# A change to a kernel

A Trainium2 kernel in Tile for eight cores. Each change is traced through the code before it is run; then its result is given, and at the end why.

## The inputs

From the reference program:

~~~python
kernel_name = 'mk_adaln_d2_jaxref_r8_0a9a56'
~~~

The reference program's inputs, by name, type and shape, before any split over the cores:

~~~text
L0_attn_x: bfloat16 [4, 512, 128]
L0_attn_Wqkv: bfloat16 [384, 128]
L0_attn_Wout: bfloat16 [128, 128]
L0_attn_bout: bfloat16 [128]
L0_ffn_rms_w: bfloat16 [128]
L0_ffn_gate_w: bfloat16 [8, 128]
L0_ffn_W1: bfloat16 [8, 128, 512]
L0_ffn_b1: bfloat16 [8, 512]
L0_ffn_W2: bfloat16 [8, 512, 128]
L0_ffn_b2: bfloat16 [8, 128]
L0_c: bfloat16 [4, 128]
L0_wmod: bfloat16 [128, 768]
L1_attn_past_states: bfloat16 [2, 1, 256, 128]
L1_attn_Wq: bfloat16 [128, 128]
L1_attn_bq: bfloat16 [128]
L1_attn_Wk: bfloat16 [128, 128]
L1_attn_bk: bfloat16 [128]
L1_attn_Wv: bfloat16 [128, 128]
L1_attn_bv: bfloat16 [128]
L1_attn_Wo: bfloat16 [128, 128]
L1_attn_bo: bfloat16 [128]
L1_attn_Wrq: bfloat16 [128, 128]
L1_attn_brq: bfloat16 [128]
L1_attn_Wrk: bfloat16 [128, 128]
L1_attn_brk: bfloat16 [128]
L1_attn_Wrv: bfloat16 [128, 128]
L1_attn_brv: bfloat16 [128]
L1_attn_Wg: bfloat16 [256, 128]
L1_attn_bg: bfloat16 [128]
L1_ffn_Wg: bfloat16 [128, 8]
L1_ffn_W1: bfloat16 [8, 128, 512]
L1_ffn_W3: bfloat16 [8, 128, 512]
L1_ffn_W2: bfloat16 [8, 512, 128]
L1_c: bfloat16 [4, 128]
L1_wmod: bfloat16 [128, 768]
~~~

## The kernel

This version passes the check below.

~~~python
import contextlib
import numpy as np
import concourse.bass as bass
import concourse.tile as tile
from concourse import mybir
from concourse.libnrt import (
    PhysicalAddress,
    get_dma_mask_from_physical,
    logical_to_physical_core_id,
)
F32 = mybir.dt.float32
BF = mybir.dt.bfloat16
FH = mybir.dt.float16
ALU = mybir.AluOpType
ACTF = mybir.ActivationFunctionType
AX = mybir.AxisListType
SCALE = 8.0 ** -0.5
NEG = -1.0e30
def input_shard_spec():
    b = ("core_a", "core_b")
    return {
        "L0_attn_x": (b, None, None),
        "L0_c": (b, None),
        "L1_c": (b, None),
    }
def _tables():
    cols = {}
    parts = []
    off = 0
    def add(name, a):
        nonlocal off
        a = np.asarray(a, np.float32)
        cols[name] = (off, a.shape[1])
        parts.append(a)
        off += a.shape[1]
    p = np.arange(128)
    r = p % 32
    add("ident", np.eye(128))
    add("sgq", -1.0 * ((r >= 8) & (r < 16))[:, None])
    sk = -1.0 * ((r >= 16) & (r < 24))
    add("sgk", np.stack([sk + (r == 24), sk + (r == 25)], 1))
    add("hm", np.stack([p // 32 == j for j in range(4)], 1))
    add("aug", np.stack([r == 24, r == 25], 1))
    add("e0", np.broadcast_to(p[:, None] == 0, (128, 128)))
    add("iota8", np.broadcast_to(np.arange(8), (128, 8)))
    mk = np.zeros((2, 128, 64), np.float32)
    mq = np.zeros((2, 128, 256), np.float32)
    for c in range(2):
        a = np.arange(64)
        mk[c] = np.where(p[:, None] <= 2 * a[None] + c, 0.0, NEG)
        mq[c] = np.where(np.arange(256)[None] <= 2 * p[:, None] + c, 0.0, NEG)
    common = np.concatenate(parts, 1)
    return common, cols, np.concatenate([mk, mq], 2)
def kernel(tc, ins, outs):
    nc = tc.nc
    out = outs[0]
    V, S, G, T = nc.vector, nc.scalar, nc.gpsimd, nc.tensor
    common, cols, percore = _tables()
    groups = [list(range(8))]
    NCOM = common.shape[1]
    com_d = nc.inline_tensor(common, name="com_tab")
    per_d = nc.inline_tensor(percore, name="per_tab")
    pid = nc.partition_id()
    par = pid % 2
    st = contextlib.ExitStack()
    with st:
        wp = st.enter_context(tc.sbuf_pool(name="w", bufs=1))
        sp = st.enter_context(tc.sbuf_pool(name="s", bufs=2))
        pmx = st.enter_context(tc.psum_pool(name="pmx", bufs=3))
        pex = st.enter_context(tc.psum_pool(name="pex", bufs=2))
        po = st.enter_context(tc.psum_pool(name="po", bufs=1))
        pm = st.enter_context(tc.psum_pool(name="pm", bufs=2))
        def bmx():
            return pmx.tile([128, 512], F32, name="mx")
        def bex():
            return pex.tile([128, 512], F32, name="ex")
        def misc(dt=F32):
            return pm.tile([128, 512 if dt == F32 else 1024], dt, name="misc")
        x0 = ins["L0_attn_x"]
        SY = nc.sync
        def load(name, shape, ap, eng=None, dt=BF):
            t = wp.tile(shape, dt, name=name)
            (eng or SY).dma_start(out=t[:], in_=ap)
            return t
        def col(name, v, eng=None):
            return load(name, [128, 1], v.rearrange("(d o) -> d o", o=1), eng)
        xf = load("xf", [128, 4, 128], x0[0].rearrange("(t p) d -> p t d", p=128))
        com = load("com", [128, NCOM], com_d[:, :], S, F32)
        c0 = load("c0", [128, 1], ins["L0_c"].rearrange("o k -> k o"))
        wqkv = load("wqkv", [128, 3, 128], ins["L0_attn_Wqkv"].rearrange("(s e) d -> e s d", s=3), S)
        wmod0 = load("wmod0", [128, 768], ins["L0_wmod"][:, :])
        per = load("per", [128, 320], per_d[bass.ds(par, 1)].rearrange("o p f -> (o p) f"), G, F32)
        xo = load("xo", [128, 2, 128], x0[0].rearrange("(b a c) d -> a c b d", c=2, b=2)[:, bass.ds(par, 1)].rearrange("a c b d -> a (c b) d"), G)
        wout = load("wout", [128, 128], ins["L0_attn_Wout"][:, :])
        gatew = load("gatew", [8, 128], ins["L0_ffn_gate_w"][:, :])
        bout_bc = load("bout_bc", [128, 128], ins["L0_attn_bout"].rearrange("(o d) -> o d", o=1).to_broadcast([128, 128]))
        rmsw = col("rmsw", ins["L0_ffn_rms_w"])
        past = load("past", [128, 4, 128], ins["L1_attn_past_states"].rearrange("q b (t p) d -> p (q b t) d", p=128))
        wl = {}
        c1 = load("c1", [128, 1], ins["L1_c"].rearrange("o k -> k o"))
        wmod1 = load("wmod1", [128, 768], ins["L1_wmod"][:, :])
        for n in ("Wrk", "Wrv", "Wq", "Wk", "Wv", "Wo", "Wrq"):
            wl[n] = load("l1" + n, [128, 128], ins["L1_attn_" + n][:, :])
        wg2 = load("wg2", [128, 2, 128], ins["L1_attn_Wg"].rearrange("(s d) e -> d s e", s=2))
        bl = {}
        for n in ("bv", "bo", "brv", "bg"):
            bl[n] = col("l1" + n, ins["L1_attn_" + n])
        wgate1 = load("wgate1", [128, 8], ins["L1_ffn_Wg"][:, :])
        b1p = wp.tile([128, 512], BF, name="b1p")
        b2p = wp.tile([128, 1024], BF, name="b2p")
        biasq = wp.tile([128, 2, 512], BF, name="biasq")
        mh = wp.tile([128, 8], F32, name="mh")
        G.memset(mh[:], -0.5)
        mpl_s, mpl_r, mpad = [], [], []
        for blk in range(2):
            a = wp.tile([128, 4, 4, 32], FH, name=f"mpls{blk}")
            V.memset(a[:], 0.0)
            mpl_s.append(a)
            a = wp.tile([128, 4, 4, 32], FH, name=f"mplr{blk}")
            V.memset(a[:], 0.0)
            mpl_r.append(a)
            a = wp.tile([128, 128], FH, name=f"mpad{blk}")
            V.memset(a[:], 0.0)
            mpad.append(a)
        pts = []
        for i in range(8):
            t = wp.tile([128, 512], FH, name=f"pt{i}")
            if i < 4:
                G.memset(t[:].rearrange("p (a k) -> p a k", a=2)[:, :, 0:64], 0.0)
            else:
                G.memset(t[:, 0:64], 0.0)
            pts.append(t)
        pt_n = [0]
        def next_pt(kind):
            pt_n[0] += 1
            return pts[pt_n[0] % 4 + 4 * kind] if kind < 2 else pts[pt_n[0] % 8]
        va0 = wp.tile([128, 4, 16, 17], FH, name="va0")
        var = wp.tile([128, 4, 16, 17], FH, name="var")
        va1 = wp.tile([128, 4, 16, 17], FH, name="va1")
        for a in (va0, var, va1):
            V.memset(a[:, :, :, 16:17], 1.0)
        V.memset(b1p[:], 0.0)
        V.memset(b2p[:], 0.0)
        V.memset(biasq[:], 0.0)
        w1 = load("w1", [128, 8, 512], ins["L0_ffn_W1"].rearrange("e d f -> d e f"))
        w2 = load("w2", [128, 8, 4, 128], ins["L0_ffn_W2"].rearrange("e (f c) d -> f e c d", c=4))
        SY.dma_start(out=b1p[0:8, :], in_=ins["L0_ffn_b1"][:, :])
        SY.dma_start(out=b2p[0:1, :], in_=ins["L0_ffn_b2"].rearrange("(o e) d -> o (e d)", o=1))
        for i, n in enumerate(("bq", "brq")):
            for r in range(3):
                SY.dma_start(out=biasq[0:1, i].rearrange("p (h z) -> p h z", z=32)[:, :, 8 * r:8 * r + 8],
                             in_=ins["L1_attn_" + n].rearrange("(o h e) -> o h e", o=1, e=8))
        f1 = load("f1", [128, 8, 512], ins["L1_ffn_W1"].rearrange("e d f -> d e f"))
        def tab(name):
            o, n = cols[name]
            return com[:, o:o + n]
        hT1 = wp.tile([128, 2, 2, 128], FH, name="hT1")
        hTp = wp.tile([128, 2, 2, 128], FH, name="hTp")
        every = wp.tile([128, 8, 256], BF, name="every")
        V.memset(every[:], 0.0)
        cc = st.enter_context(tc.collective(replica_groups=groups, shared_outs=[hTp[:], every[:]], sems=3))
        sem_x = cc.sems[0:2]
        sem_g = cc.sems[2]
        idf = tab("ident")
        idb = wp.tile([128, 128], BF, name="idb")
        V.tensor_copy(idb[:], idf)
        sgq, sgk, aug, iota8, hm = tab("sgq"), tab("sgk"), tab("aug"), tab("iota8"), tab("hm")
        acopy = lambda o, i: S.activation(o, i, ACTF.Copy)
        idh = wp.tile([128, 128], FH, name="idh")
        acopy(idh[:], idf)
        mkb = wp.tile([128, 64], BF, name="mkb")
        mqb = wp.tile([128, 256], BF, name="mqb")
        e0 = wp.tile([128, 128], BF, name="e0")
        def rstd(ms_ap, n, eps, nm):
            v = sp.tile([128, n], F32, name=f"v{n}{nm}")
            V.tensor_scalar(v[:], ms_ap, eps, None, ALU.add)
            r = sp.tile([128, n], F32, name=f"r{n}{nm}")
            G.tensor_tensor(r[:], v[:], mh[:, 0:n], ALU.pow)
            return r
        def stats(aps, nm):
            n = len(aps)
            bs = sp.tile([128, n, 6], F32, name=f"bs{n}{nm}")
            mv = sp.tile([128, n, 2], F32, name=f"mv{n}{nm}")
            for i, a in enumerate(aps):
                V.bn_stats(bs[:, i], a)
                V.bn_aggr(mv[:, i], bs[:, i])
            return mv
        def lnorm(dst_list, aps, nm):
            mv = stats(aps, nm)
            r = rstd(mv[:, :, 1], len(aps), 1e-5, nm)
            for i, a in enumerate(aps):
                V.tensor_scalar(dst_list[i], a, mv[:, i, 0:1], r[:, i:i + 1], ALU.subtract, ALU.mult)
        zf = wp.tile([128, 4, 128], F32, name="zf")
        lnorm([zf[:, i] for i in range(4)], [xf[:, i] for i in range(4)], "a")
        def mods(ct, wm, nm):
            sg = sp.tile([128, 1], F32, name="sg")
            S.activation(sg[:], ct[:], ACTF.Tanh, scale=0.5)
            sc = sp.tile([128, 1], F32, name="sc")
            hc = sp.tile([128, 1], F32, name="hc")
            V.tensor_scalar(hc[:], ct[:], 0.5, None, ALU.mult)
            V.scalar_tensor_tensor(sc[:], sg[:], 1.0, hc[:], ALU.add, ALU.mult)
            s3 = wp.tile([128, 3], BF, name="s3" + nm)
            rs = sp.tile([128, 1], F32, name="rs_")
            V.tensor_copy(s3[:, 0:1], sc[:])
            V.tensor_tensor(rs[:], sc[:], s3[:, 0:1], ALU.subtract)
            V.tensor_copy(s3[:, 1:2], rs[:])
            V.tensor_tensor(s3[:, 2:3], rs[:], s3[:, 1:2], ALU.subtract)
            ps = misc()
            for s in range(6):
                for k in range(3):
                    T.matmul(ps[:, s:s + 1], wm[:, s * 128:(s + 1) * 128], s3[:, k:k + 1], start=(k == 0), stop=(k == 2))
            mt = wp.tile([128, 6], F32, name="mt" + nm)
            V.tensor_copy(mt[:], ps[:, 0:6])
            V.tensor_scalar(mt[:, 1:2], mt[:, 1:2], 1.0, None, ALU.add)
            V.tensor_scalar(mt[:, 4:5], mt[:, 4:5], 1.0, None, ALU.add)
            mr = wp.tile([128, 4, 128], F32, name="mr" + nm)
            ps = misc()
            for k in range(3):
                T.matmul(ps[:, 0:512], s3[:, k:k + 1].to_broadcast([128, 128]), wm[:, 256:768], start=(k == 0), stop=(k == 2))
            S.activation(mr[:].rearrange("p s d -> p (s d)"), ps[:], ACTF.Copy)
            V.tensor_scalar(mr[:, 2], mr[:, 2], 1.0, None, ALU.add)
            def clampg(g, n):
                a = sp.tile([128, n], F32, name=f"cga{n}")
                b = sp.tile([128, n], F32, name=f"cgb{n}")
                V.tensor_scalar(b[:], g, -0.25, None, ALU.min)
                V.scalar_tensor_tensor(a[:], g, 0.25, b[:], ALU.max, ALU.subtract)
                V.scalar_tensor_tensor(a[:], g, 0.0, a[:], ALU.is_ge, ALU.mult)
                V.tensor_tensor(g, a[:], b[:], ALU.add)
            clampg(mr[:, 0], 128)
            clampg(mr[:, 3], 128)
            clampg(mt[:, 2:3], 1)
            return mt, mr
        mt0, mr0 = mods(c0, wmod0, "0")
        def replicate(name, src, eng):
            t = wp.tile([128, 4, 4, 32], BF, name=name)
            G.memset(t[:, :, :, 24:32], 0.0)
            for r in range(3):
                eng(t[:, :, :, 8 * r:8 * r + 8], src.rearrange("p (g j e) -> p g j e", g=4, j=4))
            return t
        def trps(src, n=128):
            ps = misc(BF)
            T.transpose(ps[:, 0:n], src, idb[0:n, 0:n])
            return ps[:, 0:n]
        wq0 = replicate("wq0", trps(wqkv[:, 0]), acopy)
        wk0 = replicate("wk0", trps(wqkv[:, 1]), acopy)
        wv0 = wp.tile([128, 128], BF, name="wv0")
        acopy(wv0[:], trps(wqkv[:, 2]))
        woutT = wp.tile([128, 128], F32, name="woutT")
        acopy(woutT[:], trps(wout[:]))
        gwT = wp.tile([128, 8], F32, name="gwT")
        acopy(gwT[:], trps(gatew[:], 8))
        gcopy = lambda o, i: G.tensor_copy(o, i)
        gcopy(mqb[:], per[:, 64:320])
        gcopy(mkb[:], per[:, 0:64])
        gcopy(e0[:], tab("e0"))
        b2x = b2p
        G.tensor_scalar(b2x[:], b2p[:], 2.0, None, ALU.mult)
        wrk1 = replicate("wrk1", wl["Wrk"][:], gcopy)
        wk1 = replicate("wk1", wl["Wk"][:], gcopy)
        wq1 = replicate("wq1", wl["Wq"][:], gcopy)
        wrq1 = replicate("wrq1", wl["Wrq"][:], gcopy)
        wo1 = wp.tile([128, 128], F32, name="wo1")
        gcopy(wo1[:], wl["Wo"][:])
        wgt = wp.tile([128, 8], F32, name="wgt")
        gcopy(wgt[:], wgate1[:])
        def ksplit(dst, ps, p):
            n = ps.shape[1]
            t = sp.tile([128, 512], FH, name="kst")
            S.activation(t[:, 0:n], ps, ACTF.Identity, bias=aug[:, p:p + 1])
            V.scalar_tensor_tensor(dst, t[:, 0:n], sgk[:, p:p + 1], ps, ALU.mult, ALU.add)
        def vsplit(va, kb, n, ps):
            v = ps.rearrange("p (k h e) -> p k h e", k=n, h=16)
            for k in range(n):
                S.activation(va[:, kb + k, :, 0:8], v[:, k], ACTF.Copy)
                V.tensor_tensor(va[:, kb + k, :, 8:16], v[:, k], va[:, kb + k, :, 0:8], ALU.subtract)
        def qsplit(ps):
            t = sp.tile([128, 512], FH, name="qst")
            S.activation(t[:], ps, ACTF.Copy)
            q = sp.tile([128, 4, 128], FH, name="qs")
            V.scalar_tensor_tensor(q[:].rearrange("p g q -> p (g q)"), t[:], sgq[:, 0:1], ps, ALU.mult, ALU.add)
            return q
        def attn_max(key, st_, kz, P, causal, blk):
            qs = st_["q"]
            mpl = (mpl_s if P == 1 else mpl_r)[blk]
            cq = sp.tile([128, 4, 128], FH, name="cq")
            st_["cq"] = cq
            small = causal and blk == 0
            for un in range(8 if small else 16):
                b = bmx()
                if small:
                    for i in range(2):
                        h = 2 * un + i
                        T.matmul(b[:, 256 * i:256 * i + 256], idb[:], mqb[:], start=True, stop=False)
                        T.matmul(b[:, 256 * i:256 * i + 256], qs[:, h // 4], kz[:, h, 0:256], start=False, stop=True)
                    h0, n = 2 * un, 2
                else:
                    h0, n = un, 1
                    if causal:
                        T.matmul(b[:, 256:512], idb[:], mqb[:], start=True, stop=False)
                        T.matmul(b[:, 256:512], qs[:, h0 // 4], kz[:, h0, 256:512], start=False, stop=True)
                        T.matmul(b[:, 0:256], qs[:, h0 // 4], kz[:, h0, 0:256], start=True, stop=True)
                    else:
                        T.matmul(b[:], qs[:, h0 // 4], kz[:, h0], start=True, stop=True)
                g, j = h0 // 4, h0 % 4
                if P == 2:
                    V.tensor_reduce(mpl[:, g, j, 24:26], b[:].rearrange("p (q t) -> p q t", q=2), AX.X, ALU.max, negate=True)
                else:
                    V.tensor_reduce(mpl[:, g, j:j + n, 24], b[:].rearrange("p (a t) -> p a t", a=n), AX.X, ALU.max, negate=True)
                if (h0 + n) % 8 == 0:
                    mps = misc()
                    for i, k in enumerate((g - 1, g)):
                        T.matmul(mps[:, i * 128:(i + 1) * 128], mpl[:, k].rearrange("p j z -> p (j z)"), idh[:], start=True, stop=True)
                    V.tensor_tensor(cq[:, g - 1:g + 1], mps[:, 0:256].rearrange("p (g q) -> p g q", q=128), qs[:, g - 1:g + 1], ALU.add)
                yield
        def attn_exp(key, st_, kz, va, P, causal, blk):
            cq = st_["cq"]
            t1 = sp.tile([128, 2, 2, 16, 8], F32, name="t1")[:, 0:P]
            small = causal and blk == 0
            kind = (0 if small else 1) if causal else 2
            for p in range(P):
                ot = po.tile([128, 512], F32, name="o")
                o = ot[:, 0:272].rearrange("p (h e) -> p h e", h=16)
                pend = []
                for un in range(8 if small or P == 2 else 16):
                    if small:
                        pcs = [(256 * i + 128 * s, 2 * un + i, 1 - s, 64 * (1 - s)) for i in range(2) for s in range(2)]
                    elif causal:
                        pcs = [(128 * s, un, 3 - s, 64 * (s == 0)) for s in range(4)]
                    elif P == 2:
                        pcs = [(256 * i + 128 * s, 2 * un + i, 2 * p + s, 0) for i in range(2) for s in range(2)]
                    else:
                        pcs = [(128 * s, un, s, 0) for s in range(4)]
                    b = bex()
                    for c_, h, kb, q0 in pcs:
                        diag = causal and kb >= (0 if small else 2)
                        T.matmul(b[:, c_ + q0:c_ + 128], kz[:, h, kb * 128:(kb + 1) * 128], cq[:, h // 4, q0:128], start=True, stop=not diag)
                        if diag:
                            T.matmul(b[:, c_ + q0:c_ + q0 + 64], idb[:], mkb[:], start=False, stop=True)
                    pt = next_pt(kind)
                    if small:
                        v = lambda t: t[:].rearrange("p (a k) -> p a k", a=2)[:, :, 64:256]
                    elif causal:
                        v = lambda t: t[:, 64:512]
                    else:
                        v = lambda t: t[:]
                    S.activation(v(pt), v(b), ACTF.Exp, scale=SCALE)
                    def pv(pcs=pcs, pt=pt):
                        hs_ = [x[1] for x in pcs]
                        for k, (c_, h, kb, q0) in enumerate(pcs):
                            T.matmul(o[:, h], pt[:, c_:c_ + 128], va[:, kb, h], start=(k == 0 or hs_[k - 1] != h),
                                     stop=(k == len(pcs) - 1 or hs_[k + 1] != h))
                    pend.append(pv)
                    if len(pend) > 2:
                        pend.pop(0)()
                    yield
                for f_ in pend:
                    f_()
                rc = sp.tile([128, 16], F32, name="rc")
                V.reciprocal(rc[:], o[:, :, 16])
                V.tensor_tensor(t1[:, p].rearrange("p l h e -> p h l e"), o[:, :, 0:16].rearrange("p h (l e) -> p h l e", l=2),
                                rc[:].unsqueeze(2).unsqueeze(3).to_broadcast([128, 16, 2, 8]), ALU.mult)
                yield
            ps = misc()
            n = 2 * P
            tv = t1.rearrange("p a l h e -> p (a l) (h e)")
            for k in range(n):
                T.matmul(ps[:, 0:128], tv[:, k], idf, start=(k == 0), stop=(k == n - 1))
            st_["c"] = ps[:, 0:128]
            yield
        tp = misc()
        for i in range(4):
            T.transpose(tp[:, i * 128:(i + 1) * 128], zf[:, i], idf)
        hf = wp.tile([128, 512], F32, name="hf")
        hTs = wp.tile([128, 2, 512], FH, name="hTs")
        V.tensor_scalar(hf[:], tp[:], mt0[:, 1:2], mt0[:, 0:1], ALU.mult, ALU.add)
        acopy(hTs[:, 0], hf[:])
        V.tensor_tensor(hTs[:, 1], hf[:], hTs[:, 0], ALU.subtract)
        hq = wp.tile([128, 2, 2, 128], FH, name="hq")
        for l in range(2):
            V.tensor_copy(hq[:, l], hTs[:, l].rearrange("p (b a c) -> p c b a", c=2, b=2)[:, bass.ds(par, 1)].rearrange("p c b a -> p (c b) a"))
        def keys(ks, kz, w, parts, off, n, aug_half, key, eng):
            for g in range(4):
                b = bex()
                for k, a in enumerate(parts):
                    T.matmul(b[:, 0:n], w[:, g].rearrange("p j z -> p (j z)"), a, start=(k == 0), stop=(k == len(parts) - 1))
                if aug_half:
                    for p in range(2):
                        ksplit(ks[:, g, 256 * p:256 * p + 256], b[:, 256 * p:256 * p + 256], p)
                else:
                    ksplit(ks[:, g, off:off + n], b[:, 0:n], 0)
                yield
                variants(kz, ks, range(4 * g, 4 * g + 4), off, n, eng)
                yield
        def variants(kz, ks, hs, c0_, n, eng):
            for h in hs:
                if eng(h) == "act":
                    S.activation(kz[:, h, c0_:c0_ + n], ks[:, h // 4, c0_:c0_ + n], ACTF.Copy, scale=hm[:, h % 4:h % 4 + 1])
                else:
                    V.tensor_scalar(kz[:, h, c0_:c0_ + n], ks[:, h // 4, c0_:c0_ + n], hm[:, h % 4:h % 4 + 1], None, ALU.mult)
        mixed = lambda h: "act" if h % 4 == 3 else "dve"
        def values(va, kb, w, parts):
            ps = misc()
            for i, pl in enumerate(parts):
                for k, a in enumerate(pl):
                    T.matmul(ps[:, i * 128:(i + 1) * 128], a, w, start=(k == 0), stop=(k == len(pl) - 1))
            vsplit(va, kb, len(parts), ps[:, 0:128 * len(parts)])
        ks0 = wp.tile([128, 4, 512], FH, name="ks0")
        kz0 = wp.tile([128, 16, 512], FH, name="kz0")
        kzr = wp.tile([128, 16, 512], FH, name="kzr")
        kz1 = kz0
        xb = wp.tile([128, 2, 128], F32, name="xb")
        gab = wp.tile([128, 128], F32, name="gab")
        V.tensor_tensor(gab[:], mr0[:, 0], bout_bc[:], ALU.mult)
        for blk in range(2):
            V.tensor_tensor(xb[:, blk], xo[:, blk], gab[:], ALU.add)
        rmsf = wp.tile([128, 1], F32, name="rmsf")
        V.tensor_copy(rmsf[:], rmsw[:])
        ksr = wp.tile([128, 4, 512], FH, name="ksr")
        prep = {}
        def prep_gen():
            prep["m1"] = mods(c1, wmod1, "1")
            yield
            tp = misc(BF)
            for i in range(4):
                T.transpose(tp[:, i * 128:(i + 1) * 128], past[:, i], idb[:])
            pT = wp.tile([128, 512], BF, name="pT")
            acopy(pT[:], tp[:, 0:512])
            yield
            yield from keys(ksr, kzr, wrk1, [pT[:]], 0, 512, True, "KR", lambda h: "dve")
            values(var, 0, wl["Wrv"][:], [[pT[:, kb * 128:(kb + 1) * 128]] for kb in range(4)])
            bf = wp.tile([128, 4], F32, name="bf")
            for i, n in enumerate(("bv", "bo", "brv", "bg")):
                V.tensor_copy(bf[:, i:i + 1], bl[n][:])
            bop = wp.tile([128, 1], F32, name="bop")
            ps = misc()
            T.matmul(ps[:, 0:1], wl["Wo"][:], bl["bv"][:], start=True, stop=True)
            V.tensor_tensor(bop[:], ps[:, 0:1], bf[:, 1:2], ALU.add)
            bgh = wp.tile([128, 1], F32, name="bgh")
            V.tensor_scalar(bgh[:], bf[:, 3:4], 0.5, None, ALU.mult)
            prep["bop"], prep["bgh"], prep["brv"] = bop, bgh, bf[:, 2:3]
            yield
        x1 = wp.tile([128, 2, 128], F32, name="x1")
        x2 = wp.tile([128, 2, 128], F32, name="x2")
        x3 = wp.tile([128, 2, 128], F32, name="x3")
        def bc_mask(m8, pool):
            r = []
            for i in range(2):
                bv = pool()[:].rearrange("p (e q) -> p e q", e=4)
                for e in range(4):
                    T.matmul(bv[:, e], m8[:, 4 * i + e:4 * i + e + 1].to_broadcast([128, 128]), idh[:], start=True, stop=True)
                r.append(bv)
            return r
        def top8(lps):
            lg = sp.tile([128, 8], F32, name="lg")
            V.tensor_copy(lg[:], lps)
            v8 = sp.tile([128, 8], F32, name="v8")
            i8 = sp.tile([128, 8], mybir.dt.uint32, name="i8")
            V.max(v8[:], lg[:])
            V.max_index(i8[:], v8[:], lg[:])
            i8f = sp.tile([128, 8], F32, name="i8f")
            V.tensor_copy(i8f[:], i8[:])
            return lg, v8, i8f
        def exchange(blk):
            for arm in tc.SwitchCoreId([mybir.EngineType.Pool], n=512):
                lg = arm.logical
                peer = lg - lg % 8 + ((lg % 8) ^ 1)
                pd = logical_to_physical_core_id(peer, arm.node_id_4, trn_type="TRN2")
                ps_ = logical_to_physical_core_id(lg, arm.node_id_4, trn_type="TRN2")
                pa = PhysicalAddress.from_phys(pd)
                mask = get_dma_mask_from_physical(ps_, pd)
                cc.remote_dma(hTp[:, blk], hT1[:, blk], remote_sem=sem_x[blk], pid=pa.pnc, routing_id=pa.rid, dma_engine_mask=mask)
        def l0_query(st_, blk):
            ps = misc()
            for g in range(4):
                for l in range(2):
                    T.matmul(ps[:, g * 128:(g + 1) * 128], wq0[:, g].rearrange("p j z -> p (j z)"), hq[:, l, blk], start=(l == 0), stop=(l == 1))
            st_["q"] = qsplit(ps[:])
        def l0_tail(st_, blk):
            ct = sp.tile([128, 128], F32, name="ct")
            acopy(ct[:], st_["c"])
            yield
            ps = misc()
            T.matmul(ps[:, 0:128], ct[:], woutT[:], start=True, stop=True)
            yield
            t = sp.tile([128, 128], F32, name="t0")
            V.tensor_tensor(t[:], ps[:, 0:128], mr0[:, 0], ALU.mult)
            V.tensor_tensor(x1[:, blk], t[:], xb[:, blk], ALU.add)
            z = sp.tile([128, 128], F32, name="z")
            lnorm([z[:]], [x1[:, blk]], "b")
            yield
            V.tensor_tensor(z[:], z[:], mr0[:, 2], ALU.mult)
            V.tensor_tensor(z[:], z[:], mr0[:, 1], ALU.add)
            mv = stats([z[:]], "c")
            ms = sp.tile([128, 1], F32, name="ms")
            V.scalar_tensor_tensor(ms[:], mv[:, 0, 0:1], mv[:, 0, 0:1], mv[:, 0, 1:2], ALU.mult, ALU.add)
            r = rstd(ms[:], 1, 1e-6, "c")
            yield
            zh = sp.tile([128, 128], F32, name="zh")
            V.tensor_scalar(zh[:], z[:], r[:], None, ALU.mult)
            yield
            tp = misc()
            T.transpose(tp[:, 0:128], zh[:], idf)
            xn = sp.tile([128, 128], F32, name="xn")
            S.activation(xn[:], tp[:, 0:128], ACTF.Copy, scale=rmsf[:])
            yield
            xs = sp.tile([128, 2, 128], FH, name="xs")
            V.tensor_copy(xs[:, 0], xn[:])
            V.tensor_tensor(xs[:, 1], xn[:], xs[:, 0], ALU.subtract)
            yield
            ps = misc()
            T.matmul(ps[:, 0:8], xn[:], gwT[:], start=True, stop=True)
            lg, v8, i8f = top8(ps[:, 0:8])
            yield
            nm = sp.tile([128, 1], F32, name="nm")
            V.tensor_scalar(nm[:], v8[:, 0:1], -1.0, None, ALU.mult)
            ex = sp.tile([128, 8], F32, name="ex")
            se = sp.tile([128, 1], F32, name="se")
            S.activation(ex[:], lg[:], ACTF.Exp, bias=nm[:], accum_out=se[:])
            rs = sp.tile([128, 1], F32, name="rs")
            V.reciprocal(rs[:], se[:])
            mp = mpad[blk]
            V.tensor_scalar(mp[:, 0:8], iota8, i8f[:, 0:1], None, ALU.is_equal)
            mw = sp.tile([128, 8], F32, name="mw")
            V.tensor_scalar(mw[:], mp[:, 0:8], rs[:], 0.5, ALU.mult, ALU.mult)
            yield
            mb = bc_mask(mp[:, 0:8], bmx)
            mbs = sp.tile([128, 8, 128], FH, name="mbs")
            for i in range(2):
                acopy(mbs[:, 4 * i:4 * i + 4], mb[i])
            yield
            ps = misc()
            T.matmul(ps[:, 0:128], mp[:], idh[:], start=True, stop=True)
            mT = sp.tile([128, 128], FH, name="mT")
            acopy(mT[:], ps[:, 0:128])
            yield
            xm = sp.tile([128, 2, 8, 128], FH, name="xm")
            for l in range(2):
                V.tensor_tensor(xm[:, l], mbs[:], xs[:, l].unsqueeze(1).to_broadcast([128, 8, 128]), ALU.mult)
            yield
            hp = misc()
            for fc in range(4):
                for e in range(8):
                    for l in range(2):
                        T.matmul(hp[:, fc * 128:(fc + 1) * 128], w1[:, e].rearrange("p (f c) -> p c f", c=4)[:, fc], xm[:, l, e], start=(e == 0 and l == 0), stop=False)
                T.matmul(hp[:, fc * 128:(fc + 1) * 128], b1p[:].rearrange("p (f c) -> p c f", c=4)[:, fc], mT[:], start=False, stop=True)
                yield
            th = sp.tile([128, 512], F32, name="th")
            S.activation(th[:], hp[:], ACTF.Tanh, scale=0.5)
            hsf = sp.tile([128, 512], F32, name="hsf")
            V.scalar_tensor_tensor(hsf[:], th[:], 1.0, hp[:], ALU.add, ALU.mult)
            hs = sp.tile([128, 2, 4, 128], FH, name="hs")
            hsv = hs[:].rearrange("p l c q -> p l (c q)")
            acopy(hsv[:, 0], hsf[:])
            V.tensor_tensor(hsv[:, 1], hsf[:], hsv[:, 0], ALU.subtract)
            yield
            b = [bmx(), bmx()]
            for g in range(2):
                T.matmul(b[g][:], e0[:], b2x[:, 512 * g:512 * g + 512], start=True, stop=False)
                for l in range(2):
                    for fc in range(4):
                        T.matmul(b[g][:].rearrange("p (e d) -> p e d", e=4), hs[:, l, fc], w2[:, 4 * g:4 * g + 4, fc], start=False, stop=(l == 1 and fc == 3))
                    yield
            bv = lambda e: b[e // 4][:, (e % 4) * 128:(e % 4 + 1) * 128]
            acc = [sp.tile([128, 128], F32, name=f"acc{i}") for i in range(2)]
            for k in range(2):
                V.tensor_scalar(acc[k][:], bv(k), mw[:, k:k + 1], None, ALU.mult)
            for e in range(2, 8):
                V.scalar_tensor_tensor(acc[e % 2][:], bv(e), mw[:, e:e + 1], acc[e % 2][:], ALU.mult, ALU.add)
            V.tensor_tensor(acc[1][:], acc[0][:], acc[1][:], ALU.add)
            t = sp.tile([128, 128], F32, name="t0")
            V.tensor_tensor(t[:], acc[1][:], mr0[:, 3], ALU.mult)
            V.tensor_tensor(x2[:, blk], t[:], x1[:, blk], ALU.add)
            yield
            z1 = sp.tile([128, 128], F32, name="z")
            lnorm([z1[:]], [x2[:, blk]], "d")
            yield
            tp = misc()
            T.transpose(tp[:, 0:128], z1[:], idf)
            yield
            h1 = sp.tile([128, 128], F32, name="h1")
            mt1 = prep["m1"][0]
            V.tensor_scalar(h1[:], tp[:, 0:128], mt1[:, 1:2], mt1[:, 0:1], ALU.mult, ALU.add)
            V.tensor_copy(hT1[:, blk, 0], h1[:])
            V.tensor_tensor(hT1[:, blk, 1], h1[:], hT1[:, blk, 0], ALU.subtract)
            exchange(blk)
            yield
        def adv(g, n=1000):
            for _ in range(n):
                try:
                    next(g)
                except StopIteration:
                    return
        def merge(*jobs):
            tot = max(n for _, n in jobs)
            done = [0] * len(jobs)
            for t in range(1, tot + 1):
                for i, (g, n) in enumerate(jobs):
                    while done[i] * tot < n * t:
                        adv(g, 1)
                        done[i] += 1
        A = [{}, {}]
        f3, f2 = w1, w2
        ks1 = ks0
        def key_part(part, src):
            c_ = slice(128 * part, 128 * part + 128)
            b = bex()
            for g in range(4):
                for l in range(2):
                    T.matmul(b[:, g * 128:(g + 1) * 128], wk1[:, g].rearrange("p j z -> p (j z)"), src[:, l], start=(l == 0), stop=(l == 1))
            t = sp.tile([128, 512], FH, name="kst")
            S.activation(t[:], b[:], ACTF.Identity, bias=aug[:, 0:1])
            V.scalar_tensor_tensor(ks1[:, :, c_], t[:].rearrange("p (g k) -> p g k", g=4), sgk[:, 0:1], b[:].rearrange("p (g k) -> p g k", g=4), ALU.mult, ALU.add)
            yield
            kv = kz1[:].rearrange("p (g j) k -> p j g k", j=4)
            for j in range(4):
                if j == 3:
                    S.activation(kv[:, j, :, c_], ks1[:, :, c_], ACTF.Copy, scale=hm[:, j:j + 1])
                else:
                    V.tensor_scalar(kv[:, j, :, c_], ks1[:, :, c_], hm[:, j:j + 1], None, ALU.mult)
            yield
        def val_part(part, src):
            values(va1, part, wl["Wv"][:], [[src[:, l] for l in range(2)]])
        yo = wp.tile([128, 2, 128], BF, name="yo")
        def qproj(w, parts, bi):
            ps = misc()
            for g in range(4):
                for k, a in enumerate(parts):
                    T.matmul(ps[:, g * 128:(g + 1) * 128], w[:, g].rearrange("p j z -> p (j z)"), a, start=(k == 0), stop=False)
                T.matmul(ps[:, g * 128:(g + 1) * 128], biasq[:, bi, g * 128:(g + 1) * 128], e0[:], start=False, stop=True)
            return qsplit(ps[:])
        def l1_mid(st_, blk):
            bop = prep["bop"]
            ct = sp.tile([128, 128], F32, name="ct")
            acopy(ct[:], st_["c"])
            yield
            ps = misc()
            T.matmul(ps[:, 0:128], wo1[:], ct[:], start=True, stop=True)
            yield
            oT = sp.tile([128, 128], F32, name="oT")
            V.tensor_scalar(oT[:], ps[:, 0:128], bop[:], None, ALU.add)
            os_ = sp.tile([128, 2, 128], FH, name="os")
            V.tensor_copy(os_[:, 0], oT[:])
            V.tensor_tensor(os_[:, 1], oT[:], os_[:, 0], ALU.subtract)
            st_["q"] = qproj(wrq1, [os_[:, 0], os_[:, 1]], 1)
            st_["oT"], st_["os"] = oT, os_
            yield
        def l1_mix(st_, blk):
            oT, os_ = st_["oT"], st_["os"]
            mt1, bgh, brv = prep["m1"][0], prep["bgh"], prep["brv"]
            rT = sp.tile([128, 128], F32, name="rT")
            V.tensor_scalar(rT[:], st_["c"], 0.5, brv, ALU.mult, ALU.add)
            rTh = sp.tile([128, 128], FH, name="rTh")
            V.tensor_copy(rTh[:], rT[:])
            yield
            ps = misc()
            for l in range(2):
                T.matmul(ps[:, 0:128], wg2[:, 0], os_[:, l], start=(l == 0), stop=False)
            T.matmul(ps[:, 0:128], wg2[:, 1], rTh[:], start=False, stop=True)
            tg = sp.tile([128, 128], F32, name="tg")
            S.activation(tg[:], ps[:, 0:128], ACTF.Tanh, scale=0.5, bias=bgh[:])
            yield
            df = sp.tile([128, 128], F32, name="df")
            V.tensor_tensor(df[:], rT[:], oT[:], ALU.subtract)
            V.scalar_tensor_tensor(df[:], tg[:], 1.0, df[:], ALU.add, ALU.mult)
            V.scalar_tensor_tensor(df[:], df[:], 0.5, oT[:], ALU.mult, ALU.add)
            mx = sp.tile([128, 128], F32, name="mx")
            V.tensor_scalar(mx[:], df[:], mt1[:, 2:3], None, ALU.mult)
            yield
            tp = misc()
            T.transpose(tp[:, 0:128], mx[:], idf)
            yield
            V.tensor_tensor(x3[:, blk], x2[:, blk], tp[:, 0:128], ALU.add)
            z = sp.tile([128, 128], F32, name="z")
            lnorm([z[:]], [x3[:, blk]], "e")
            yield
            tp = misc()
            T.transpose(tp[:, 0:128], z[:], idf)
            yield
            xf3 = sp.tile([128, 128], F32, name="xn")
            V.tensor_scalar(xf3[:], tp[:, 0:128], mt1[:, 4:5], mt1[:, 3:4], ALU.mult, ALU.add)
            xn = sp.tile([128, 128], FH, name="xn3")
            acopy(xn[:], xf3[:])
            yield
            ps = misc()
            T.matmul(ps[:, 0:8], xf3[:], wgt[:], start=True, stop=True)
            lg, v8, i8f = top8(ps[:, 0:8])
            yield
            dd = sp.tile([128, 1], F32, name="dd")
            V.tensor_tensor(dd[:], v8[:, 0:1], v8[:, 1:2], ALU.subtract)
            th = sp.tile([128, 1], F32, name="th1")
            S.activation(th[:], dd[:], ACTF.Tanh, scale=0.5)
            wa = sp.tile([128, 1], F32, name="wa")
            V.tensor_scalar(wa[:], th[:], 0.5, 0.5, ALU.mult, ALU.add)
            wb = sp.tile([128, 1], F32, name="wb")
            V.tensor_scalar(wb[:], th[:], -0.5, 0.5, ALU.mult, ALU.add)
            ma = sp.tile([128, 8], F32, name="ma")
            V.tensor_scalar(ma[:], iota8, i8f[:, 0:1], wa[:], ALU.is_equal, ALU.mult)
            mb_ = sp.tile([128, 8], F32, name="mb_")
            V.tensor_scalar(mb_[:], iota8, i8f[:, 1:2], wb[:], ALU.is_equal, ALU.mult)
            m8 = sp.tile([128, 8], FH, name="m8")
            V.tensor_tensor(m8[:], ma[:], mb_[:], ALU.add)
            yield
            mb = bc_mask(m8[:], bmx)
            xm = sp.tile([128, 2, 8, 128], FH, name="xm")[:, 0]
            for i in range(2):
                V.tensor_tensor(xm[:, 4 * i:4 * i + 4], mb[i], xn[:].unsqueeze(1).to_broadcast([128, 4, 128]), ALU.mult)
            st_["xn"], st_["xm"] = xn, xm
            yield
        def l1_ffn(st_, blk):
            xn, xm = st_["xn"], st_["xm"]
            yt = po.tile([128, 512], F32, name="o")
            y = yt[:, 0:128]
            for e in range(8):
                b1, b3 = bex(), bmx()
                for fc in range(4):
                    T.matmul(b1[:, fc * 128:(fc + 1) * 128], f1[:, e].rearrange("p (f c) -> p c f", c=4)[:, fc], xn[:], start=True, stop=True)
                yield
                for fc in range(4):
                    T.matmul(b3[:, fc * 128:(fc + 1) * 128], f3[:, e].rearrange("p (f c) -> p c f", c=4)[:, fc], xm[:, e], start=True, stop=True)
                sl = sp.tile([128, 512], F32, name="th")
                S.activation(sl[:], b1[:], ACTF.Silu)
                g = sp.tile([128, 4, 128], FH, name="g")
                V.tensor_tensor(g[:].rearrange("p c q -> p (c q)"), b3[:], sl[:], ALU.mult)
                yield
                for fc in range(4):
                    T.matmul(y, g[:, fc], f2[:, e, fc], start=(e == 0 and fc == 0), stop=(e == 7 and fc == 3))
                yield
            t = sp.tile([128, 128], F32, name="t0")
            V.tensor_tensor(t[:], y, prep["m1"][1][:, 3], ALU.mult)
            V.tensor_tensor(yo[:, blk], t[:], x3[:, blk], ALU.add)
            yield
        B = [{}, {}]
        def l1_query(blk):
            B[blk]["q"] = qproj(wq1, [hT1[:, blk, l] for l in range(2)], 0)
        def l1_keys(blk):
            yield from key_part(2 * blk, hT1[:, blk])
            if not blk:
                l1_query(blk)
                yield
            cc.wait_inc(sem_x[blk], 16, acquire=[hTp[:, blk]])
            yield from key_part(2 * blk + 1, hTp[:, blk])
        def l1_late():
            yield
            l1_query(1)
            for blk in range(2):
                yield
                val_part(2 * blk, hT1[:, blk])
                yield
                val_part(2 * blk + 1, hTp[:, blk])
        def l1_back(blk):
            yield from attn_exp("", B[blk], kz1, va1, 1, False, blk)
            yield from l1_mid(B[blk], blk)
        def l1_rec(blk):
            yield from attn_exp("", B[blk], kzr, var, 2, False, blk)
            yield from l1_mix(B[blk], blk)
        def l0_vals():
            values(va0, 0, wv0[:], [[hTs[:, l, kb * 128:(kb + 1) * 128] for l in range(2)] for kb in range(4)])
            yield
        def l0_back(blk):
            yield from attn_exp("", A[blk], kz0, va0, 1, True, blk)
            yield from l0_tail(A[blk], blk)
        k0 = keys(ks0, kz0, wk0, [hTs[:, 0], hTs[:, 1]], 0, 512, False, "", mixed)
        l0_query(A[0], 0)
        adv(k0, 2)
        m0 = attn_max("", A[0], kz0, 1, True, 0)
        m1 = attn_max("", A[1], kz0, 1, True, 1)
        adv(m0, 2)
        adv(k0, 2)
        adv(m0, 2)
        l0_query(A[1], 1)
        adv(l0_vals())
        adv(k0, 2)
        b0, b1 = l0_back(0), l0_back(1)
        merge((m0, 2), (b0, 2))
        adv(k0, 2)
        merge((m0, 2), (b0, 2))
        adv(m0), adv(k0)
        merge((m1, 8), (b0, 4))
        pg = prep_gen()
        merge((m1, 8), (b0, 7), (b1, 8))
        merge((b1, 8), (b0, 6), (pg, 2))
        merge((b0, 13), (b1, 13), (pg, 4))
        adv(b0, 2)
        merge((b1, 4), (b0, 4))
        adv(b0)
        q0 = l1_keys(0)
        merge((b1, 6), (q0, 6), (pg, 5))
        adv(q0), adv(pg), adv(b1)
        SY.dma_start(out=f3[:], in_=ins["L1_ffn_W3"].rearrange("e d f -> d e f"))
        SY.dma_start(out=f2[:], in_=ins["L1_ffn_W2"].rearrange("e (f c) d -> f e c d", c=4))
        adv(l1_keys(1))
        m0, m1 = attn_max("", B[0], kz1, 1, False, 0), attn_max("", B[1], kz1, 1, False, 1)
        e0_, e1_ = l1_back(0), l1_back(1)
        merge((m0, 8), (l1_late(), 6))
        merge((m0, 8), (e0_, 8))
        merge((m1, 8), (e0_, 9))
        merge((m1, 4), (e0_, 6))
        adv(e0_)
        merge((m1, 4), (e1_, 5))
        adv(m1)
        m0 = attn_max("", B[0], kzr, 2, False, 0)
        merge((m0, 8), (e1_, 12))
        r0, r1 = l1_rec(0), l1_rec(1)
        merge((m0, 4), (e1_, 6))
        adv(e1_)
        merge((m0, 4), (r0, 4))
        adv(m0)
        m1 = attn_max("", B[1], kzr, 2, False, 1)
        merge((m1, 8), (r0, 9))
        merge((m1, 8), (r0, 8), (r1, 4))
        adv(m1)
        merge((r1, 15), (r0, 10))
        adv(r0)
        f0, f1_ = l1_ffn(B[0], 0), l1_ffn(B[1], 1)
        merge((f0, 22), (r1, 11))
        adv(r1), adv(f0)
        adv(f1_)
        outv = out.rearrange("b (k a c) d -> b a c k d", c=2, k=2)
        nc.sync.dma_start(out=outv[0][:, 0], in_=yo[:])
        for arm in tc.SwitchCoreId([mybir.EngineType.Pool], n=512):
            lg = arm.logical
            rk = lg % 8
            if rk != 0:
                pd = logical_to_physical_core_id(lg - rk, arm.node_id_4, trn_type="TRN2")
                ps_ = logical_to_physical_core_id(lg, arm.node_id_4, trn_type="TRN2")
                pa = PhysicalAddress.from_phys(pd)
                mask = get_dma_mask_from_physical(ps_, pd)
                cc.remote_dma(every[:, rk], yo[:].rearrange("p k d -> p (k d)"), remote_sem=sem_g, pid=pa.pnc, routing_id=pa.rid, dma_engine_mask=mask)
            else:
                cc.wait_inc(sem_g, 16 * 3 + 8 * 4, acquire=[every[:]])
        ev = every[:].rearrange("p (b c) (k d) -> p b c k d", c=2, k=2)
        nc.sync.dma_start(out=outv[0][:, 1], in_=ev[:, 0, 1])
        for i in range(2, 8):
            b, k = i // 2, i % 2
            (nc.sync if k else S).dma_start(out=out.rearrange("b (k a c) d -> b k a c d", c=2, k=2)[b, k], in_=ev[:, b, :, k])
~~~

## The check

Each version is built for the chip and then run in the instruction-level simulator with its race detector on. The run must end, and the outputs must be finite and agree with the reference within bounds. A version can fail by a data race, a semaphore race, a deadlock, NaN or inf, wrong values, a read of memory that it has not written, or a refusal by the build. The simulator fills memory that was never written with NaN and refuses most reads of bytes that still belong to an earlier tile. Tile gives a tile its slot at its first write; tiles of one tag take their slots in the order in which the code first writes them, while other ready work may be reordered; a deadlock over slots is found when the kernel is built.

## Change 1, to the kernel above

~~~diff
--- before.py
+++ after.py
@@ -109,8 +109,6 @@
         b1p = wp.tile([128, 512], BF, name="b1p")
         b2p = wp.tile([128, 1024], BF, name="b2p")
         biasq = wp.tile([128, 2, 512], BF, name="biasq")
-        mh = wp.tile([128, 8], F32, name="mh")
-        G.memset(mh[:], -0.5)
         mpl_s, mpl_r, mpad = [], [], []
         for blk in range(2):
             a = wp.tile([128, 4, 4, 32], FH, name=f"mpls{blk}")
@@ -140,8 +138,8 @@
         for a in (va0, var, va1):
             V.memset(a[:, :, :, 16:17], 1.0)
         V.memset(b1p[:], 0.0)
-        V.memset(b2p[:], 0.0)
-        V.memset(biasq[:], 0.0)
+        G.memset(b2p[:], 0.0)
+        G.memset(biasq[:], 0.0)
         w1 = load("w1", [128, 8, 512], ins["L0_ffn_W1"].rearrange("e d f -> d e f"))
         w2 = load("w2", [128, 8, 4, 128], ins["L0_ffn_W2"].rearrange("e (f c) d -> f e c d", c=4))
         SY.dma_start(out=b1p[0:8, :], in_=ins["L0_ffn_b1"][:, :])
@@ -157,7 +155,6 @@
         hT1 = wp.tile([128, 2, 2, 128], FH, name="hT1")
         hTp = wp.tile([128, 2, 2, 128], FH, name="hTp")
         every = wp.tile([128, 8, 256], BF, name="every")
-        V.memset(every[:], 0.0)
         cc = st.enter_context(tc.collective(replica_groups=groups, shared_outs=[hTp[:], every[:]], sems=3))
         sem_x = cc.sems[0:2]
         sem_g = cc.sems[2]
@@ -172,9 +169,9 @@
         mqb = wp.tile([128, 256], BF, name="mqb")
         e0 = wp.tile([128, 128], BF, name="e0")
         def rstd(ms_ap, n, eps, nm):
+            r = sp.tile([128, n], F32, name=f"r{n}{nm}")
             v = sp.tile([128, n], F32, name=f"v{n}{nm}")
             V.tensor_scalar(v[:], ms_ap, eps, None, ALU.add)
-            r = sp.tile([128, n], F32, name=f"r{n}{nm}")
             G.tensor_tensor(r[:], v[:], mh[:, 0:n], ALU.pow)
             return r
         def stats(aps, nm):
@@ -188,8 +185,13 @@
         def lnorm(dst_list, aps, nm):
             mv = stats(aps, nm)
             r = rstd(mv[:, :, 1], len(aps), 1e-5, nm)
+            if nm == "a":
+                G.tensor_scalar(one[:], r[:, 0:1], 0.0, 1.0, ALU.mult, ALU.add)
             for i, a in enumerate(aps):
                 V.tensor_scalar(dst_list[i], a, mv[:, i, 0:1], r[:, i:i + 1], ALU.subtract, ALU.mult)
+        one = wp.tile([128, 1], F32, name="one")
+        mh = wp.tile([128, 8], F32, name="mh")
+        G.memset(mh[:], -0.5)
         zf = wp.tile([128, 4, 128], F32, name="zf")
         lnorm([zf[:, i] for i in range(4)], [xf[:, i] for i in range(4)], "a")
         def mods(ct, wm, nm):
@@ -249,12 +251,12 @@
         acopy(woutT[:], trps(wout[:]))
         gwT = wp.tile([128, 8], F32, name="gwT")
         acopy(gwT[:], trps(gatew[:], 8))
-        gcopy = lambda o, i: G.tensor_copy(o, i)
+        gcopy = lambda o, i: G.tensor_scalar(o, i, one[:], None, ALU.mult)
         gcopy(mqb[:], per[:, 64:320])
         gcopy(mkb[:], per[:, 0:64])
         gcopy(e0[:], tab("e0"))
-        b2x = b2p
-        G.tensor_scalar(b2x[:], b2p[:], 2.0, None, ALU.mult)
+        e2 = wp.tile([128, 128], BF, name="e2")
+        G.tensor_scalar(e2[:], tab("e0"), 2.0, None, ALU.mult)
         wrk1 = replicate("wrk1", wl["Wrk"][:], gcopy)
         wk1 = replicate("wk1", wl["Wk"][:], gcopy)
         wq1 = replicate("wq1", wl["Wq"][:], gcopy)
@@ -451,12 +453,11 @@
                 r.append(bv)
             return r
         def top8(lps):
-            lg = sp.tile([128, 8], F32, name="lg")
-            V.tensor_copy(lg[:], lps)
+            lg = lps
             v8 = sp.tile([128, 8], F32, name="v8")
             i8 = sp.tile([128, 8], mybir.dt.uint32, name="i8")
-            V.max(v8[:], lg[:])
-            V.max_index(i8[:], v8[:], lg[:])
+            V.max(v8[:], lg)
+            V.max_index(i8[:], v8[:], lg)
             i8f = sp.tile([128, 8], F32, name="i8f")
             V.tensor_copy(i8f[:], i8[:])
             return lg, v8, i8f
@@ -490,9 +491,9 @@
             yield
             V.tensor_tensor(z[:], z[:], mr0[:, 2], ALU.mult)
             V.tensor_tensor(z[:], z[:], mr0[:, 1], ALU.add)
-            mv = stats([z[:]], "c")
             ms = sp.tile([128, 1], F32, name="ms")
-            V.scalar_tensor_tensor(ms[:], mv[:, 0, 0:1], mv[:, 0, 0:1], mv[:, 0, 1:2], ALU.mult, ALU.add)
+            zq = sp.tile([128, 128], F32, name="zq")
+            S.activation(zq[:], z[:], ACTF.Square, scale=128.0 ** -0.5, accum_out=ms[:])
             r = rstd(ms[:], 1, 1e-6, "c")
             yield
             zh = sp.tile([128, 128], F32, name="zh")
@@ -515,7 +516,7 @@
             V.tensor_scalar(nm[:], v8[:, 0:1], -1.0, None, ALU.mult)
             ex = sp.tile([128, 8], F32, name="ex")
             se = sp.tile([128, 1], F32, name="se")
-            S.activation(ex[:], lg[:], ACTF.Exp, bias=nm[:], accum_out=se[:])
+            S.activation(ex[:], lg, ACTF.Exp, bias=nm[:], accum_out=se[:])
             rs = sp.tile([128, 1], F32, name="rs")
             V.reciprocal(rs[:], se[:])
             mp = mpad[blk]
@@ -538,34 +539,52 @@
                 V.tensor_tensor(xm[:, l], mbs[:], xs[:, l].unsqueeze(1).to_broadcast([128, 8, 128]), ALU.mult)
             yield
             hp = misc()
-            for fc in range(4):
+            hs = sp.tile([128, 2, 4, 128], FH, name="hs")
+            hsv = hs[:].rearrange("p l c q -> p l (c q)")
+            th = sp.tile([128, 512], F32, name="th")
+            hsf = sp.tile([128, 512], F32, name="hsf")
+            def w1_part(fc):
                 for e in range(8):
                     for l in range(2):
                         T.matmul(hp[:, fc * 128:(fc + 1) * 128], w1[:, e].rearrange("p (f c) -> p c f", c=4)[:, fc], xm[:, l, e], start=(e == 0 and l == 0), stop=False)
+                    if e == 3:
+                        yield
                 T.matmul(hp[:, fc * 128:(fc + 1) * 128], b1p[:].rearrange("p (f c) -> p c f", c=4)[:, fc], mT[:], start=False, stop=True)
                 yield
-            th = sp.tile([128, 512], F32, name="th")
-            S.activation(th[:], hp[:], ACTF.Tanh, scale=0.5)
-            hsf = sp.tile([128, 512], F32, name="hsf")
-            V.scalar_tensor_tensor(hsf[:], th[:], 1.0, hp[:], ALU.add, ALU.mult)
-            hs = sp.tile([128, 2, 4, 128], FH, name="hs")
-            hsv = hs[:].rearrange("p l c q -> p l (c q)")
-            acopy(hsv[:, 0], hsf[:])
-            V.tensor_tensor(hsv[:, 1], hsf[:], hsv[:, 0], ALU.subtract)
+            def silu_half(k):
+                c_ = slice(256 * k, 256 * k + 256)
+                S.activation(th[:, c_], hp[:, c_], ACTF.Tanh, scale=0.5)
+                V.scalar_tensor_tensor(hsf[:, c_], th[:, c_], 1.0, hp[:, c_], ALU.add, ALU.mult)
+                acopy(hsv[:, 0, c_], hsf[:, c_])
+                V.tensor_tensor(hsv[:, 1, c_], hsf[:, c_], hsv[:, 0, c_], ALU.subtract)
+            yield from w1_part(0)
+            yield from w1_part(1)
+            silu_half(0)
+            yield from w1_part(2)
+            yield from w1_part(3)
+            silu_half(1)
             yield
             b = [bmx(), bmx()]
-            for g in range(2):
-                T.matmul(b[g][:], e0[:], b2x[:, 512 * g:512 * g + 512], start=True, stop=False)
-                for l in range(2):
-                    for fc in range(4):
-                        T.matmul(b[g][:].rearrange("p (e d) -> p e d", e=4), hs[:, l, fc], w2[:, 4 * g:4 * g + 4, fc], start=False, stop=(l == 1 and fc == 3))
-                    yield
+            for k in range(2):
+                for g in range(2):
+                    if k == 0:
+                        T.matmul(b[g][:], e2[:], b2p[:, 512 * g:512 * g + 512], start=True, stop=False)
+                    for l in range(2):
+                        for fc in (2 * k, 2 * k + 1):
+                            T.matmul(b[g][:].rearrange("p (e d) -> p e d", e=4), hs[:, l, fc], w2[:, 4 * g:4 * g + 4, fc], start=False, stop=(k == 1 and l == 1 and fc == 3))
+                        yield
             bv = lambda e: b[e // 4][:, (e % 4) * 128:(e % 4 + 1) * 128]
             acc = [sp.tile([128, 128], F32, name=f"acc{i}") for i in range(2)]
+            ys = sp.tile([128, 4, 128], F32, name="ys")
+            for e in range(4):
+                S.activation(ys[:, e], bv(4 + e), ACTF.Copy, scale=mw[:, 4 + e:5 + e])
             for k in range(2):
                 V.tensor_scalar(acc[k][:], bv(k), mw[:, k:k + 1], None, ALU.mult)
-            for e in range(2, 8):
+            for e in range(2, 4):
                 V.scalar_tensor_tensor(acc[e % 2][:], bv(e), mw[:, e:e + 1], acc[e % 2][:], ALU.mult, ALU.add)
+            V.tensor_tensor(ys[:, 0:2], ys[:, 0:2], ys[:, 2:4], ALU.add)
+            for k in range(2):
+                V.tensor_tensor(acc[k][:], acc[k][:], ys[:, k], ALU.add)
             V.tensor_tensor(acc[1][:], acc[0][:], acc[1][:], ALU.add)
             t = sp.tile([128, 128], F32, name="t0")
             V.tensor_tensor(t[:], acc[1][:], mr0[:, 3], ALU.mult)
@@ -779,12 +798,12 @@
         pg = prep_gen()
         merge((m1, 8), (b0, 7), (b1, 8))
         merge((b1, 8), (b0, 6), (pg, 2))
-        merge((b0, 13), (b1, 13), (pg, 4))
-        adv(b0, 2)
-        merge((b1, 4), (b0, 4))
+        merge((b1, 14), (b0, 17), (pg, 9))
+        adv(pg)
+        merge((b1, 8), (b0, 8))
         adv(b0)
         q0 = l1_keys(0)
-        merge((b1, 6), (q0, 6), (pg, 5))
+        merge((b1, 6), (q0, 6))
         adv(q0), adv(pg), adv(b1)
         SY.dma_start(out=f3[:], in_=ins["L1_ffn_W3"].rearrange("e d f -> d e f"))
         SY.dma_start(out=f2[:], in_=ins["L1_ffn_W2"].rearrange("e (f c) d -> f e c d", c=4))
~~~

### Trace

1. The diff, hunk by hunk.
   - `mh` and its memset move below `lnorm`.
   - The memsets of `b2p` and `biasq` move from V to G.
   - The memset of `every` (128 x 8 x 256 BF) is removed.
   - In `rstd`, `r` is declared before `v`.
   - `lnorm` "a" writes a new `one`. `gcopy` becomes a multiply by `one`.
   - New `e2` holds 2·e0, and `b2p` is no longer doubled.
   - `top8` works on PSUM directly, and the later Exp reads PSUM.
   - `ms` comes from a Square with `accum_out`. New tag `zq`.
   - The W1 loop is split into `w1_part` and `silu_half`. The W2 loop is reordered over `k`. Half of the expert sum goes through ScalarE into new tag `ys`.
   - The merge counts change.

2. `mh` and `one`. Are they bound and written before use? `rstd` and `lnorm` look the names up when called. The first call, `lnorm(..., "a")`, comes after `one = wp.tile`, `mh = wp.tile` and `G.memset(mh[:], -0.5)`. `one` is r·0+1, with r = (var+1e-5)^-0.5, which is finite, so it is exactly 1. Each `gcopy` comes later and reads it as a [128,1] fp32 scalar on SBUF operands. GpSimd touches no PSUM here: the replicates with PSUM sources use `acopy`. In `rstd` a slot comes at the first write, so swapping the declarations changes no order. This closes.

3. `e2` and `b2p`. The old product was e0ᵀ·(2·b2p); the new one is (2·e0)ᵀ·b2p. Row 0 alone is nonzero, and doubling is exact in bf16. `G.memset(b2p[:], 0.0)` is traced before the DMA into row 0, and Tile orders that overlap. `biasq` is alike. Values are equal.

4. `lg = lps`. The `misc` tile now lives one yield longer, and `pm` has two slots. Can a later misc tile wait for a reader that waits for it? The Exp needs `nm`, made from `v8`, made from the same tile; no other misc tile feeds it. `V.max` and `V.max_index` take one PSUM tensor each, legal by the PSUM page of the Trainium skill; all 8 columns were written by the gate matmul. In L1 the returned `lg` is not read. No cycle.

5. `ms`. Square with scale 128^-0.5 sums z²/128 over 128 columns, the mean square. The old mean²+variance is the same number. `accum_out` is used the same way for `se`, with no seed. `zq` is written and never read, so it frees at once.

6. `hp`. Part 0 opens columns 0:128 with start at e=0,l=0 and closes with the `b1p` matmul; parts 1, 2 and 3 follow in order, so no two groups are open together. The start of part 2 clears bits of the bank but no data, by the same skill page. `silu_half(0)` reads columns 0:256 while parts 2 and 3 write 256:512 of the same bank: a collision? The tracker serialises same-bank accesses of two engines within a tensor, so part 2 waits for those reads. `hsv[:, 0]` is written before the subtract that reads it, for both halves. Closed.

7. W2. For k=0, g=0, `b[0]` gets the bias with start=True over 512 columns, then l=0,1 with fc=0,1; g=1 does the same in `b[1]`. k=1 adds fc=2,3, and stop falls on k=1,l=1,fc=3. Each bank has eight data products plus bias, as before. The groups sit in different banks.
   Slots: `pmx` has three. If both blocks hold one tile and want a second, one block gets the third slot and finishes; `bc_mask` tiles free after their copies. No deadlock.

8. Sum. acc0=e0+e2, acc1=e1+e3, ys0=e4+e6, ys1=e5+e7; all eight are added once. ScalarE reads `b[1]` and VectorE reads `b[0]`, separate banks. Scales are `mw[:, 4:5]` through `mw[:, 7:8]`. This agrees.

9. Merge counts. The tail of block 0 now has 33 yields: 12 up to `xm`, 8 for W1, 1, 8 for W2, and 4 more. Attention for block 0 has 10. It had 2+2+4+7+6=21 steps, so 11 of the tail; 17 makes 28, and 8 more pass 33. `exchange(0)` is therefore traced before `q0`. `prep["m1"]` is set in `(pg, 2)`, before `h1`. Block 1: attention 18, steps 16, then 14 gives tail 12, then 20, then 26, and `adv(b1)` ends it. `sem_x` waits stay after their sends. The hold of `hp` needs nothing from `pg`, so two pm slots suffice.

10. Space grows by about 5 KiB (`ys` 2 x 2 KiB, `zq` 2 x 512 B, `e2` 256 B, less removals). A rough total is near 190 KiB against 208 KiB.

11. `every`. Who writes it now? Only `cc.remote_dma(every[:, rk], ...)` from ranks 1 to 7 into rank 0. On rank 0 the reads are `ev[:, 0, 1]`, slot 1, and `ev[:, b, :, k]` for b=1..3, slots 2 to 7, all after `wait_inc(sem_g, 16 * 3 + 8 * 4, ...)`. For the 80: four ranks with increments of 8 and three of 16 give exactly 80, so all seven arrivals are needed. Slot 0 is never read on rank 0; `yo` supplies it.
    On ranks 1 to 7 the output DMAs still stand outside the arm and copy `every`, which nothing wrote there, into those ranks' `out`. Does that reach the checked result? In the earlier version these ranks put zeros in most rows and their own rows in slot 0, and it passed, so their `out` is not what is compared. `hTp` is likewise a shared output without a local write. The bytes belong to no earlier tile, as the pool has one buffer per tag. What remains is whether a plain copy of filler on those ranks is itself reported; the printed lines do not settle this.

12. Weighing. Arithmetic, PSUM groups, slots and semaphores all close. The riskiest access is the unwritten `every` on ranks 1 to 7; on rank 0 it is closed by `cc.wait_inc(sem_g, 16 * 3 + 8 * 4, acquire=[every[:]])`. The forecast is a pass, with a real remainder for a report of the filler as NaN or as an unwritten read.

Verdict before the run: it passes the check (chance of passing: 63 in 100).

### Result

The version read memory that it had not written, or went out of bounds.

~~~text
concourse.bass_interp.WorkerFailure: Worker process crashed during simulation: 2 (exit code 1), 3 (exit code 1), 4 (exit code 1), 5 (exit code 1), 6 (exit code 1), 7 (exit code 1), 8 (exit code 1)
Worker 2 raised RuntimeError: Attempt to read data for sbuf tensor every_229 (id: 58) accessed memory that's uninitialized
(The other workers' errors are in this exception's `raised`, and on stderr.)
~~~

## Why change 1 failed

Another version passed the same check. Against the failing version:

~~~diff
--- before.py
+++ after.py
@@ -155,6 +155,7 @@
         hT1 = wp.tile([128, 2, 2, 128], FH, name="hT1")
         hTp = wp.tile([128, 2, 2, 128], FH, name="hTp")
         every = wp.tile([128, 8, 256], BF, name="every")
+        G.memset(every[:].bitcast(F32), 0.0)
         cc = st.enter_context(tc.collective(replica_groups=groups, shared_outs=[hTp[:], every[:]], sems=3))
         sem_x = cc.sems[0:2]
         sem_g = cc.sems[2]
~~~

The change deletes `V.memset(every[:], 0.0)`, the only local write of `every`. What remains are the remote writes `cc.remote_dma(every[:, rk], ...)`, all aimed at the group's rank 0 (`lg - rk`). Ranks 1 to 7 receive nothing.

The output code stands outside the `SwitchCoreId` arms, so every core runs `nc.sync.dma_start(out=outv[0][:, 1], in_=ev[:, 0, 1])` and the loop over `ev[:, b, :, k]`. On ranks 1 to 7 these DMAs read bytes of `every` that nobody wrote. The message names `every_229` and calls its memory uninitialized. The exception lists workers 2 to 8, seven of them, which matches the seven senders if workers count from 1; the listing shows only worker 2's error text.

The rule comes from the task's check and the message: a DMA's read of unwritten SBUF is refused, whether or not the value matters.

The repair's `G.memset(every[:].bitcast(F32), 0.0)` writes all 4096 bytes per partition as 1024 fp32 zeros. On rank 0 slots 1 to 7 are overwritten by the senders and slot 0 is not read, so there the memset changes no result.

It only satisfies the checker: without it, on a chip, those ranks would likely copy stale bytes into their own `out`, while rank 0's rows, the ones holding all results, stay right. This was not run on a chip.

The trace in hindsight. Step 11 found the place: "On ranks 1 to 7 the output DMAs still stand outside the arm and copy `every`, which nothing wrote there". It then said "the printed lines do not settle this". They did: the check lists "a read of memory that it has not written" as a failure by itself, with no condition that the value reach a compared output. That those ranks' `out` is not compared was beside the point. That `hTp` also has no local write is true, but the likeness ends there: every core is a peer of one other (`^ 1`) and receives each block of `hTp` before it reads that block, whereas ranks 1 to 7 never receive `every`.

Step 11's count (3·16 + 4·8 = 80) is only a split that fits the constant; the increments per rank are not printed. Step 10's "near 190 KiB" was never added up. In step 5, `zq` was said to be written and never read, which is right and harmless.

To carry over. When a memset of a buffer filled by remote writes is removed, list for each core which slices it receives and which it reads. A read outside the core switch runs on cores that receive nothing, and this check refuses a DMA's read of unwritten SBUF bytes even where the result is not compared.
